# Pairing the row tiles of the K turn through DRAM, and reordering the tail of the batch on ScalarE and VectorE

A Trainium2 kernel in raw Bass, reviewed for correctness before it was run.

## The reference

~~~python
import numpy as np
import jax
import jax.numpy as jnp
def _softmax(x, axis=-1):
    return jax.nn.softmax(x, axis=axis)
def _gelu(x):
    return jax.nn.gelu(x, approximate=True)
def _silu(x):
    return jax.nn.silu(x)
def _sigmoid(x):
    return jax.nn.sigmoid(x)
def _layernorm(x, axis=-1, eps=1e-05):
    m = jnp.mean(x, axis=axis, keepdims=True)
    v = jnp.var(x, axis=axis, keepdims=True)
    return (x - m) / jnp.sqrt(v + eps)
def _scatter_add(tgt, idx, src, axis=0):
    return tgt.at[idx].add(src)
def _segment_sum(src, seg, n):
    return jax.ops.segment_sum(src, seg, n)
kernel_name = 'mk_adj_resnorm_d1_adj_r2_7bb461'
def setup_inputs(seed: int=0):
    np.random.seed(seed)
    _w = jnp.asarray
    def _rec_inputs():
        import jax
        import jax.numpy as jnp
        _gk = jax.random.key(seed)
        x = 7.22e-05 + 1 * jax.random.normal(jax.random.fold_in(_gk, 1), (16, 512, 512), jnp.float32)
        _w = (1.0 + jnp.arange(512, dtype=jnp.float32)) ** (-0.5)
        _w = _w / _w.mean()
        _pij = jnp.clip(0.0078125 * _w[:, None] * _w[None, :], 0.0, 1.0)
        _a = jax.random.uniform(jax.random.fold_in(_gk, 2), (512, 512)) < _pij
        _a = jnp.logical_or(_a, jnp.eye(512, dtype=bool))
        _af = _a.astype(jnp.float32)
        adj = _af
        return (x, adj)
    x, adj = _rec_inputs()
    def _L0_gnn_setup():
        import jax, jax.numpy as jnp
        import numpy as np
        EPS = 1e-08
        def _row_stochastic_causal(A, causal_mask):
            A = A * causal_mask
            deg = jnp.maximum(A.sum(axis=-1, keepdims=True), EPS)
            return A / deg
        key = jax.random.key(seed)
        k = jax.random.split(key, 5)
        B, N, D = (4, 1024, 512)
        s = 1.0 / np.sqrt(D)
        h = jax.random.normal(k[0], (B, N, D), dtype=jnp.float32)
        W_lang = jax.random.normal(k[1], (D, D), dtype=jnp.float32) * s
        W_grav = jax.random.normal(k[2], (D, D), dtype=jnp.float32) * s
        W_V = jax.random.normal(k[3], (D, D), dtype=jnp.float32) * s
        W_O = jax.random.normal(k[4], (D, D), dtype=jnp.float32) * s
        causal_mask = jnp.tril(jnp.ones((N, N), dtype=jnp.float32))
        gate_logit = jnp.zeros((), jnp.float32)
        log_sigma = jnp.zeros((), jnp.float32)
        return {'h': h, 'causal_mask': causal_mask, 'W_lang': W_lang, 'W_grav': W_grav, 'W_V': W_V, 'W_O': W_O, 'gate_logit': gate_logit, 'log_sigma': log_sigma}
    _L0_gnn_all = _L0_gnn_setup()
    _L0_gnn_in = {k: v for k, v in _L0_gnn_all.items() if k in ('W_lang', 'W_grav', 'W_V', 'W_O', 'gate_logit', 'log_sigma')}
    del _L0_gnn_all
    return {'x': x, 'adj': adj, 'L0_gnn_W_lang': _L0_gnn_in['W_lang'], 'L0_gnn_W_grav': _L0_gnn_in['W_grav'], 'L0_gnn_W_V': _L0_gnn_in['W_V'], 'L0_gnn_W_O': _L0_gnn_in['W_O'], 'L0_gnn_gate_logit': _L0_gnn_in['gate_logit'], 'L0_gnn_log_sigma': _L0_gnn_in['log_sigma']}
def reference(x, adj, L0_gnn_W_lang, L0_gnn_W_grav, L0_gnn_W_V, L0_gnn_W_O, L0_gnn_gate_logit, L0_gnn_log_sigma):
    import jax
    import jax.numpy as jnp
    def _L0_gnn_ref(h, causal_mask, W_lang, W_grav, W_V, W_O, gate_logit, log_sigma):
        import jax, jax.numpy as jnp
        import numpy as np
        EPS = 1e-08
        def _row_stochastic_causal(A, causal_mask):
            A = A * causal_mask
            deg = jnp.maximum(A.sum(axis=-1, keepdims=True), EPS)
            return A / deg
        z_l = jnp.einsum('bnd,ed->bne', h, W_lang)
        z_g = jnp.einsum('bnd,ed->bne', h, W_grav)
        v = jnp.einsum('bnd,ed->bne', h, W_V)
        N = h.shape[-2]
        not_eye = 1.0 - jnp.eye(N, dtype=h.dtype)
        zn = z_l / jnp.maximum(jnp.linalg.norm(z_l, axis=-1, keepdims=True), EPS)
        A_l = jnp.maximum(jnp.einsum('bnd,bmd->bnm', zn, zn), 0.0) * not_eye
        sq = jnp.sum(z_g * z_g, axis=-1, keepdims=True)
        d2 = jnp.maximum(sq + jnp.swapaxes(sq, -1, -2) - 2.0 * jnp.einsum('bnd,bmd->bnm', z_g, z_g), 0.0)
        sigma = jnp.exp(log_sigma)
        A_g = jnp.exp(-d2 / (2.0 * sigma * sigma)) * not_eye
        K_l = _row_stochastic_causal(A_l, causal_mask)
        K_g = _row_stochastic_causal(A_g, causal_mask)
        w_l = jax.nn.sigmoid(gate_logit)
        K = w_l * K_l + (1.0 - w_l) * K_g
        out = jnp.einsum('bnm,bmd->bnd', K, v)
        return jnp.einsum('bnd,ed->bne', out, W_O)
    x = _layernorm(x + _L0_gnn_ref(x, adj, L0_gnn_W_lang, L0_gnn_W_grav, L0_gnn_W_V, L0_gnn_W_O, L0_gnn_gate_logit, L0_gnn_log_sigma), axis=-1)
    return x
_drawn_inputs = setup_inputs
def setup_inputs(seed=0):
    import zlib
    import numpy as np
    out = dict(_drawn_inputs(seed))
    spreads = {}
    factors = {}
    for name, (base, spread) in spreads.items():
        noise = np.random.default_rng([zlib.crc32(name.encode()), seed]).standard_normal(out[name].shape)
        drawn = base * np.exp(spread * noise) if base else spread * noise
        out[name] = jnp.asarray(drawn.astype(out[name].dtype))
    for name, factor in factors.items():
        out[name] = (out[name] * factor).astype(out[name].dtype)
    return out
~~~

## The kernel before

This version passed the check below.

Parts that the change does not touch are left out, as marked.

~~~python
from contextlib import ExitStack
import concourse.bass as bass
from concourse import mybir
ALU = mybir.AluOpType
ACT = mybir.ActivationFunctionType
F32 = mybir.dt.float32
F32R = mybir.dt.float32r
P = 128
EPS_DEG = 1e-8
EPS_NORM = 1e-8
EPS_LN = 1e-5
RING = 4
Q = 32
WARM_UP = 10
G_BLOCKS = [(0, 1, 2), (1, 2, 3), (2, 3), (0, 3)]
OFF_BLOCKS = [(i, j) for i in range(4) for j in G_BLOCKS[i] if j != i]
START = [(kind, k) for k in range(4) for kind in ("xT", "wgT")] + [("wlT", k) for k in range(4)]
PROLOGUE = ([("zg", k) for k in range(4)] + [("zl", k) for k in range(3)] + [("wvo", k) for k in range(4)]
            + [("zl", 3)] + [("u", k) for k in range(4)])
BATCH = ([("zg", 1, 0), ("hsq", 0, 0), ("zg", 1, 1), ("zg", 1, 2), ("zg", 1, 3), ("r", 0, 0), ("zl", 1, 0),
          ("zl", 1, 1), ("zl", 1, 2), ("zl", 1, 3), ("u", 1, 0), ("u", 1, 1), ("u", 1, 2), ("u", 1, 3)]
         + [("out", 0, i) for i in range(4)])
LAST = (BATCH[:5] + [BATCH[6], BATCH[5]] + BATCH[7:10]
# ... lines 24 to 27 left out
SPLIT = ("zg", "zl", "u", "kT")
# ... lines 29 to 43 left out
def graph_attention(nc, x, adj, w_lang, w_grav, w_v, w_o, gate_logit, log_sigma, out):
    B, N, D = x.shape
    T = N // P
    QN = P // Q
# ... lines 48 to 56 left out
    with ExitStack() as ctx:
        def sb(name, shape, dt=F32):
            return ctx.enter_context(nc.sbuf_tensor(name, shape, dt))
        def sem(name):
            return ctx.enter_context(nc.semaphore(name))
        def hi_lo(name):
            return sb(name + "_hi", [P, T, D], F32R), sb(name + "_lo", [P, T, D], F32R)
        wgT, wlT, wvo = hi_lo("wgT"), hi_lo("wlT"), hi_lo("wvo")
        xT, zg, zl, kT = hi_lo("xT"), hi_lo("zg"), hi_lo("zl"), hi_lo("kT")
        u = [hi_lo("u_even"), hi_lo("u_odd")]
        xb = sb("xb", [P, T, N])
        whole = sb("whole", [P, 2, N])
        y = sb("y", [P, T, D])
        ag = sb("ag", [P, T, N])
        al = sb("al", [P, T, N])
        mask = sb("mask", [P, T, N])
        mask_r = sb("mask_r", [P, T, N])
# ... lines 74 to 97 left out
        w_l, w_g, sigma2, inv_sigma2 = scal[:, 5:6], scal[:, 6:7], scal[:, 7:8], scal[:, 8:9]
        wg_nat, wl_nat, wo_blocks, wv_nat, wv, woT = al, ag, mask_r, xb, u[1], kT
        y_last = xb
        g_bank = [ctx.enter_context(nc.psum_tensor(f"g_bank{i}", [P, N], F32)) for i in range(T)]
        ring = [ctx.enter_context(nc.psum_tensor(f"ring{i}", [P, N], F32)) for i in range(RING)]
# ... lines 103 to 106 left out
        wl_loaded, wo_loaded, wv_loaded = sem("wl_loaded"), sem("wo_loaded"), sem("wv_loaded")
        adj_loaded, scalars_loaded = sem("adj_loaded"), sem("scalars_loaded")
        start_ready, start_hi, start_evacuated = sem("start_ready"), sem("start_hi"), sem("start_evacuated")
        ident_cleared, ident_ready, mask_ready = sem("ident_cleared"), sem("ident_ready"), sem("mask_ready")
        neg_half_ready, scalar_exps, scalar_step = sem("neg_half_ready"), sem("scalar_exps"), sem("scalar_step")
        wv_hi, wv_split = sem("wv_hi"), sem("wv_split")
        table_loaded = sem("table_loaded")
        whole_transposed, whole_hi, whole_split = sem("whole_transposed"), sem("whole_hi"), sem("whole_split")
        stream_ready, hi_written, evacuated = sem("stream_ready"), sem("hi_written"), sem("evacuated")
        gg_rows, gg_diag, gg_off, gg_full = sem("gg_rows"), sem("gg_diag"), sem("gg_off"), sem("gg_full")
        gg_copied, gl_copied = sem("gg_copied"), sem("gl_copied")
        gl_rows, gl_diag, gl_off, gl_full = sem("gl_rows"), sem("gl_diag"), sem("gl_off"), sem("gl_full")
        r_clamped, r_ready, mask_r_ready = sem("r_clamped"), sem("r_ready"), sem("mask_r_ready")
        first_mask_r_ready = sem("first_mask_r_ready")
        hsq_widened, r_widened = sem("hsq_widened"), sem("r_widened")
        exp_arg, exp_done, ag_masked, ag_scaled = sem("exp_arg"), sem("exp_done"), sem("ag_masked"), sem("ag_scaled")
        al_masked, k_ready = sem("al_masked"), sem("k_ready")
        deg_step = sem("deg_step")
        DEG_G, DEG_ALL = 3, 7
        bn_written, moments, var_ready, rstd_ready, y_done = (
            sem("bn_written"), sem("moments"), sem("var_ready"), sem("rstd_ready"), sem("y_done"))
        k_blocks = sem("k_blocks")
        kT_hi_written = sem("kT_hi_written")
        kT_split = sem("kT_split")
        off_stored = sem("off_stored")
        off_loaded = sem("off_loaded")
        k_turned = nc.dram_tensor("k_turned", [T, P, N], F32).ap()
        k_by_part = k_turned.rearrange("t (b j) (d r) -> t d j b r", j=Q, d=QN)
        k_stored = [sem(f"k_stored{i}") for i in range(T)]
        k_loaded = [sem(f"k_loaded{i}") for i in range(T)]
        off_turned = nc.dram_tensor("off_turned", [2, P, len(OFF_BLOCKS) * P], F32).ap()
        off_by_part = off_turned.rearrange("g (b j) (d r) -> g d j b r", j=Q, d=QN)
        off_wide = off[:, :, :].rearrange("p s n -> p (s n)")
        block = ctx.enter_context(nc.Block())
        def all_batches(engine, batch, last_two):
            per, per_split = len(BATCH), len(splits(BATCH))
            for b in range(B - 2):
                batch(b, b % 2, Stream(BATCH, b * per + n_pro, b * per_split + n_pro, b * per % RING))
            b = B - 2
            last_two(b, Stream(LAST, b * per + n_pro, b * per_split + n_pro, 0))
        @block.sync
        def _(sp):
            def load_blocks(tile, blocks, loaded):
                for a in range(QN):
                    sp.dma_start(tile[a * Q:(a + 1) * Q, :, :].rearrange("j k (c i) -> j k c i", i=Q),
                                 blocks[a]).then_inc(loaded, 16)
            def store_rows(b, rows=y):
                for i in range(T):
                    sp.wait_ge(y_done, b * T + (i + 1))
                    sp.dma_start(out_rows[b][i], rows[:, i, :]).then_inc(stored, 16)
            def load_residual(b):
                sp.wait_ge(stored, b * (16 * T))
                sp.dma_start(y[:, :, :], x_rows[b]).then_inc(y_loaded, 16)
            for k in range(T):
                sp.dma_start(y[:, :, k * P:(k + 1) * P], x_rows[0][:, :, k * P:(k + 1) * P])\
                    .then_inc(x0_loaded[k], 16)
            sp.dma_start(wl_nat[:, :, :], natural(w_lang)).then_inc(wl_loaded, 16)
            sp.dma_start(wv_nat[:, :, :], natural(w_v)).then_inc(wv_loaded, 16)
            load_blocks(wo_blocks, w_o_blocks, wo_loaded)
            sp.dma_start(gate_in, gate_logit.to_broadcast([P, 1])).then_inc(scalars_loaded, 16)
            sp.dma_start(sig_in, log_sigma.to_broadcast([P, 1])).then_inc(scalars_loaded, 16)
            sp.dma_start(mask[:, :, :], natural(adj)).then_inc(adj_loaded, 16)
            sp.wait_ge(wv_split, T)
            load_blocks(xb, x_blocks[1], xb_loaded)
            def turn_off(which, b, rows_done):
                g = ("g", "l").index(which)
                sp.wait_ge(rows_done, b * T + T)
                sp.dma_start(off_turned[g], off_wide).then_inc(off_stored, 16)
                sp.wait_ge(off_stored, b * 32 + (g + 1) * 16)
                for d in range(QN):
                    sp.dma_start(off_wide[d * Q:(d + 1) * Q, :].rearrange("j (b r) -> j b r", b=QN),
                                 off_by_part[g, d]).then_inc(off_loaded, 16)
            def turn_k(b):
                for i in range(T):
                    sp.wait_ge(k_blocks, b * T + (i + 1))
                    sp.dma_start(k_turned[i], ag[:, i, :]).then_inc(k_stored[i], 16)
                    if i:
                        fetch_k(b, i - 1)
                fetch_k(b, T - 1)
            def fetch_k(b, i):
                sp.wait_ge(k_stored[i], b * 16 + 16)
                for d in range(QN):
                    sp.dma_start(al[d * Q:(d + 1) * Q, i, :].rearrange("j (b r) -> j b r", b=QN),
                                 k_by_part[i, d]).then_inc(k_loaded[i], 16)
            def load_x(b):
                sp.wait_ge(whole_transposed, b * T)
                load_blocks(xb, x_blocks[b], xb_loaded)
            def batch(b, parity, stream):
                turn_off("g", b, gg_off)
                load_x(b + 2)
                turn_off("l", b, gl_off)
                if b:
                    load_residual(b)
                turn_k(b)
                store_rows(b)
            def last_two(b, stream):
                load_residual(b)
                sp.wait_ge(whole_transposed, b * T + 2 * T)
                sp.dma_start(y_last[:, :, :], x_rows[b + 1]).then_inc(y_last_loaded, 16)
                store_rows(b)
                store_rows(b + 1, y_last)
            all_batches(sp, batch, last_two)
            sp.wait_ge(stored, 16 * T * B)
        @block.tensor
        def _(pe):
            def claim_bank(n):
                if not isinstance(n, int) or n >= RING:
                    pe.wait_ge(evacuated, n - (RING - 1))
            def transposed(bank, blocks):
                for j, blk in enumerate(blocks):
                    last = nc.tensor.transpose(bank[:, j * P:(j + 1) * P], blk, ident[:, :])
# ... lines 218 to 223 left out
            def product(psum, left, right):
                for k in range(T):
                    last = product_step(psum, left, right, k)
                return last
            def column_block(pair, i):
                return lambda k: tuple(t[:, k, i * P:(i + 1) * P] for t in pair)
            def whole_row(pair):
                return lambda k: tuple(t[:, k, :] for t in pair)
            def project(bank, kind, i):
                if kind == "zg":
                    last = product(bank[:, :], column_block(wgT, i), whole_row(xT))
                elif kind == "zl":
                    last = product(bank[:, :], column_block(wlT, i), whole_row(xT))
                else:
                    last = product(bank[:, :], column_block(xT, i), whole_row(wvo))
                last.then_inc(stream_ready, 1)
            def gram_row(z, i, rows_done):
                step = G_BLOCKS[i][1] - G_BLOCKS[i][0]
                cols = slice(G_BLOCKS[i][0], G_BLOCKS[i][-1] + 1, step)
                psum = g_bank[i][:, :].rearrange("p (c n) -> p c n", n=P)[:, cols, :]
                right = [t[:, :, :].rearrange("p k (c n) -> p k c n", n=P) for t in z]
# ... lines 245 to 253 left out
            def start_tile(kind, k):
                n = START.index((kind, k))
                if n >= T:
                    pe.wait_ge(start_evacuated, n - (T - 1))
                if kind == "xT":
                    pe.wait_ge(x0_loaded[k], 16)
                elif kind == "wgT":
                    pe.wait_ge(wg_loaded[k], 16)
                elif k == 0:
                    pe.wait_ge(wl_loaded, 16)
                src = {"xT": y, "wgT": wg_nat, "wlT": wl_nat}[kind]
                transposed(g_bank[n % T], [src[:, j, k * P:(k + 1) * P] for j in range(T)]).then_inc(start_ready, 1)
            def start_zg_step(k):
                pe.wait_ge(start_evacuated, START.index(("wgT", k)) + 1)
                for i in range(T):
                    last = product_step(ring[i][:, :], column_block(wgT, i), whole_row(xT), k)
                    if k == T - 1:
                        last.then_inc(stream_ready, 1)
# ... lines 272 to 274 left out
            for k in range(1, T - 1):
                start_tile("xT", k + 1)
                start_tile("wgT", k + 1)
                start_zg_step(k)
# ... lines 279 to 297 left out
            class Steps:
# ... lines 299 to 332 left out
                def transpose_k(self, db, i):
                    bank = self.begin(("kT", db, i))
                    pe.wait_ge(k_ready, (self.b + db) * T + (i + 1))
                    transposed(bank, [al[:, i, j * P:(j + 1) * P] for j in range(T)]).then_inc(stream_ready, 1)
                def aggregate(self, db, i, parity, by_dma=False):
                    bank = self.begin(("out", db, i))
# ... lines 339 to 403 left out
        def _(act):
            act.wait_ge(neg_half_ready, 1)
            nc.scalar.activation(gate_1p, neg_half[:, 0:1], ACT.Exp).then_inc(table_loaded, 1)
            for k in range(T):
                act.dma_start(wg_nat[:, :, k * P:(k + 1) * P], natural(w_grav)[:, :, k * P:(k + 1) * P])\
                    .then_inc(wg_loaded[k], 16)
            def split_hi(bank, ready, pair, i):
                act.wait_ge(stream_ready, ready)
                nc.scalar.activation(pair[0][:, i, :], bank[:, :], ACT.Copy).then_inc(hi_written, 1)
            def whole_hi_part(b, k, pair):
                act.wait_ge(whole_transposed, b * T + (k + 1))
                nc.scalar.activation(pair[0][:, k, :], whole[:, k % 2, :], ACT.Copy).then_inc(whole_hi, 1)
            for n, (kind, k) in enumerate(START):
                act.wait_ge(start_ready, n + 1)
                nc.scalar.activation({"xT": xT, "wgT": wgT, "wlT": wlT}[kind][0][:, k, :], g_bank[n % T][:, :],
                                     ACT.Copy).then_inc(start_hi, 1)
            for n, (kind, i) in enumerate(PROLOGUE):
                split_hi(ring[n % RING], n + 1, {"zg": zg, "zl": zl, "wvo": wvo, "u": u[0]}[kind], i)
                if (kind, i) == ("zg", T - 1):
                    act.wait_ge(wv_loaded, 16)
                    for k in range(T):
                        nc.scalar.activation(wv[0][:, k, :], wv_nat[:, k, :], ACT.Copy).then_inc(wv_hi, 1)
                        if k:
                            whole_hi_part(0, k - 1, woT)
                    whole_hi_part(0, T - 1, woT)
                    act.wait_ge(scalars_loaded, 32)
                    nc.scalar.activation(gate_exp, gate_in, ACT.Exp, scale=-1.0).then_inc(scalar_exps, 1)
                    nc.scalar.activation(sigma, sig_in, ACT.Exp).then_inc(scalar_exps, 1)
            for k in range(T):
                whole_hi_part(1, k, xT)
            act.wait_ge(scalar_step, 5)
            class Steps:
                def __init__(self, b, stream):
                    self.b, self.stream = b, stream
                def hi(self, kind, db, i, pair):
                    name = (kind, db, i)
                    split_hi(ring[self.stream.bank(name)], self.stream.upto(name), pair, i)
                def hi_k(self, i):
                    act.wait_ge(k_loaded[i], self.b * (16 * QN) + 16 * QN)
                    nc.scalar.activation(kT[0][:, i, :].rearrange("p (k b i) -> p k b i", k=T, i=Q),
                                         al[:, i, :].rearrange("p (b k i) -> p k b i", k=T, i=Q), ACT.Copy)\
                        .then_inc(kT_hi_written, 1)
                def copy_off(self, db, diag_read, done, row_tiles=range(T)):
                    for i in row_tiles:
                        mine = [s for s, (a, _) in enumerate(OFF_BLOCKS) if a == i]
                        j0 = OFF_BLOCKS[mine[0]][1]
                        act.wait_ge(diag_read, (self.b + db) * T + (i + 1))
                        nc.scalar.activation(off[:, mine[0]:mine[-1] + 1, :],
                                             g_bank[i][:, j0 * P:(j0 + len(mine)) * P]
                                             .rearrange("p (c n) -> p c n", n=P), ACT.Copy).then_inc(done, 1)
                def copy_mirrors(self, which, done, banks):
                    act.wait_ge(off_loaded, self.b * (32 * QN) + (16 * QN) * (("g", "l").index(which) + 1))
                    mirrored = off_wide.rearrange("p (b s i) -> p s b i", b=QN, i=Q)
                    for j in banks:
                        mine = [s for s, (_, c) in enumerate(OFF_BLOCKS) if c == j]
                        i0 = OFF_BLOCKS[mine[0]][0]
                        nc.scalar.activation(
                            g_bank[j][:, i0 * P:(i0 + len(mine)) * P].rearrange("p (s b i) -> p s b i", b=QN, i=Q),
                            mirrored[:, mine[0]:mine[-1] + 1, :, :], ACT.Copy).then_inc(done, 1)
                def widen(self, db, ready, count, col, wide, done):
                    act.wait_ge(ready, count)
                    nc.scalar.activation(wide[:, :, :], col[:, :].unsqueeze(1).to_broadcast([P, P // T, T]),
                                         ACT.Copy).then_inc(done, 1)
                def widen_hsq(self, db):
                    self.widen(db, gg_diag, (self.b + db) * T + T, hsq, hsq_wide, hsq_widened)
                def widen_r(self, db):
                    self.widen(db, r_ready, (self.b + db) + 1, r, r_wide, r_widened)
                def exp(self, db, i):
                    act.wait_ge(exp_arg, (self.b + db) * T + (i + 1))
                    nc.scalar.activation(ag[:, i, :], ag[:, i, :], ACT.Exp, scale=inv_sigma2).then_inc(exp_done, 1)
                def scale_ag(self, db, row_tiles=range(T)):
                    act.wait_ge(deg_step, (self.b + db) * DEG_ALL + DEG_G)
                    for i in row_tiles:
                        nc.scalar.activation(ag[:, i, :], ag[:, i, :], ACT.Copy, scale=scale_g[:, i:i + 1])\
                            .then_inc(ag_scaled, 1)
            def batch(b, parity, stream):
                s = Steps(b, stream)
                s.widen_hsq(0)
                s.hi("zg", 1, 0, zg)
                s.hi("zg", 1, 1, zg)
                s.copy_mirrors("g", gg_copied, range(T))
                s.exp(0, 0)
                s.hi("zg", 1, 2, zg)
                s.exp(0, 1)
                s.exp(0, 2)
                s.exp(0, 3)
                s.widen_r(0)
                s.scale_ag(0, range(2))
                s.hi("zg", 1, 3, zg)
                s.scale_ag(0, range(2, T))
                s.hi("zl", 1, 0, zl)
                s.copy_mirrors("l", gl_copied, range(T))
                for i in range(1, T):
                    s.hi("zl", 1, i, zl)
                for i in range(3):
                    s.hi("u", 1, i, u[1 - parity])
                s.hi_k(0)
                s.hi("u", 1, 3, u[1 - parity])
                s.hi_k(1)
                for k in range(T):
                    whole_hi_part(b + 2, k, xT)
                    if k + 2 < T:
                        s.hi_k(k + 2)
            def last_two(b, stream):
                s = Steps(b, stream)
                s.copy_off(0, gg_diag, gg_off)
                s.widen_hsq(0)
                s.hi("zg", 1, 0, zg)
                s.exp(0, 0)
                s.hi("zg", 1, 1, zg)
                s.exp(0, 1)
                s.exp(0, 2)
                s.hi("zg", 1, 2, zg)
                s.exp(0, 3)
                s.hi("zg", 1, 3, zg)
                s.copy_off(0, gl_diag, gl_off)
                s.widen_r(0)
                s.hi("zl", 1, 0, zl)
                s.hi("zl", 1, 1, zl)
                s.scale_ag(0)
                s.hi("zl", 1, 2, zl)
                s.hi("zl", 1, 3, zl)
                s.hi("u", 1, 0, u[1])
                s.copy_off(1, gg_diag, gg_off, range(T - 1))
                s.hi("kT", 0, 0, kT)
                s.copy_off(1, gg_diag, gg_off, [T - 1])
                s.widen_hsq(1)
                s.hi("kT", 0, 1, kT)
                s.hi("kT", 0, 2, kT)
                s.hi("kT", 0, 3, kT)
# ... lines 534 to 542 left out
                for i in range(1, T):
                    s.hi("kT", 1, i, kT)
            all_batches(act, batch, last_two)
        @block.vector
        def _(dve):
            def split_lo(bank, hi_count, pair, i):
                dve.wait_ge(hi_written, hi_count)
                nc.vector.tensor_tensor(pair[1][:, i, :], bank[:, :], pair[0][:, i, :].bitcast(F32),
                                        ALU.subtract).then_inc(evacuated, 1)
            def whole_transpose(b, k, blocks):
# ... lines 553 to 556 left out
                nc.vector.transpose(whole[:, k % 2, :], blocks[:, k, :]).then_inc(whole_transposed, 1)
            def whole_lo_part(b, k, pair):
                dve.wait_ge(whole_hi, b * T + (k + 1))
                nc.vector.tensor_tensor(pair[1][:, k, :], whole[:, k % 2, :], pair[0][:, k, :].bitcast(F32),
                                        ALU.subtract).then_inc(whole_split, 1)
            def x_transpose(b, k):
                if k == 0:
                    dve.wait_ge(xb_loaded, b * (16 * QN))
                whole_transpose(b, k, xb)
            for n, (kind, k) in enumerate(START):
                pair = {"xT": xT, "wgT": wgT, "wlT": wlT}[kind]
                dve.wait_ge(start_hi, n + 1)
                nc.vector.tensor_tensor(pair[1][:, k, :], g_bank[n % T][:, :], pair[0][:, k, :].bitcast(F32),
                                        ALU.subtract).then_inc(start_evacuated, 1)
            for n, (kind, i) in enumerate(PROLOGUE):
                if (kind, i) == ("u", 2):
                    x_transpose(1, 0)
                    x_transpose(1, 1)
                split_lo(ring[n % RING], n + 1, {"zg": zg, "zl": zl, "wvo": wvo, "u": u[0]}[kind], i)
                if (kind, i) == ("zg", T - 1):
                    dve.wait_ge(wo_loaded, 16 * QN)
                    whole_transpose(0, 0, wo_blocks)
                    whole_transpose(0, 1, wo_blocks)
                    for k in range(T):
                        whole_lo_part(0, k, woT)
                        if k + 2 < T:
                            whole_transpose(0, k + 2, wo_blocks)
# ... lines 584 to 593 left out
            for k in range(T):
                whole_lo_part(1, k, xT)
                if k + 2 < T:
                    x_transpose(1, k + 2)
            dve.wait_ge(scalar_step, 5)
            dve.wait_ge(ident_ready, 1)
            dve.wait_ge(mask_ready, 1)
            class Steps:
                def __init__(self, b, stream):
                    self.b, self.stream = b, stream
                def rows(self, db, i):
                    return (self.b + db) * T + (i + 1)
                def lo(self, kind, db, i, pair):
                    name = (kind, db, i)
                    split_lo(ring[self.stream.bank(name)], self.stream.split_upto(name), pair, i)
                def diagonals(self, db, rows_done, factor, col, done, row_tiles=range(T), turned=None):
                    for i in row_tiles:
# ... lines 611 to 615 left out
                        if turned is not None:
                            mine = [s for s, (a, _) in enumerate(OFF_BLOCKS) if a == i]
                            j0 = OFF_BLOCKS[mine[0]][1]
                            nc.vector.transpose(
                                off_wide.rearrange("p (d s i) -> p s d i", d=QN, i=Q)[:, mine[0]:mine[-1] + 1],
                                g_bank[i][:, j0 * P:(j0 + len(mine)) * P]).then_inc(turned, 1)
                def repeat_row(self, kind, db):
# ... lines 623 to 628 left out
                def exponent(self, db, i, copied=False):
# ... lines 630 to 633 left out
                    nc.vector.scalar_tensor_tensor(
                        out=ag[:, i, :], in0=g_bank[i][:, :], scalar=hsq[:, i:i + 1], in1=row[:, :],
                        op0=ALU.subtract, op1=ALU.subtract).then_inc(exp_arg, 1)
                def exponents_row(self, db):
# ... lines 638 to 642 left out
                def mask_ag(self, db, i):
                    dve.wait_ge(exp_done, self.rows(db, i))
                    nc.vector.scalar_tensor_tensor(
                        out=ag[:, i, :], in0=ag[:, i, :], scalar=1.0, in1=mask[:, i, :],
                        op0=ALU.min, op1=ALU.mult, accum_out=sum_g[:, i:i + 1]).then_inc(ag_masked, 1)
                def scale_of_ag(self, db):
# ... lines 649 to 663 left out
                def mask_al(self, db, i, copied=False):
# ... lines 665 to 676 left out
                    nc.vector.scalar_tensor_tensor(
                        out=al[:, i, :], in0=g_bank[i][:, :], scalar=0.0, in1=mask_r[:, i, :],
                        op0=ALU.max, op1=ALU.mult, accum_out=sum_l[:, i:i + 1]).then_inc(al_masked, 1)
                def scale_of_al(self, db, first=0, end=T, earlier=0):
                    dve.wait_ge(al_masked, self.rows(db, end - 1))
                    step = (self.b + db) * DEG_ALL + (earlier * (DEG_ALL - DEG_G))
                    c = slice(first, end)
                    nc.vector.tensor_tensor(deg[:, 2, c], sum_l[:, c], r[:, c], ALU.mult).then_inc(deg_step, 1)
                    dve.wait_ge(deg_step, step + 4)
# ... lines 686 to 692 left out
                def combine(self, db, i):
                    dve.wait_ge(ag_scaled, self.rows(db, i))
                    nc.vector.scalar_tensor_tensor(
                        out=al[:, i, :], in0=al[:, i, :], scalar=scale_l[:, i:i + 1], in1=ag[:, i, :],
                        op0=ALU.mult, op1=ALU.add).then_inc(k_ready, 1)
                def turn_k(self, i):
                    dve.wait_ge(k_ready, self.rows(0, i))
                    nc.vector.transpose(ag[:, i, :].rearrange("p (d k i) -> p k d i", d=QN, i=Q), al[:, i, :])\
                        .then_inc(k_blocks, 1)
                def lo_k(self, i):
                    dve.wait_ge(kT_hi_written, self.rows(0, i))
                    nc.vector.tensor_tensor(kT[1][:, i, :].rearrange("p (k b i) -> p k b i", k=T, i=Q),
                                            al[:, i, :].rearrange("p (b k i) -> p k b i", k=T, i=Q),
                                            kT[0][:, i, :].bitcast(F32).rearrange("p (k b i) -> p k b i", k=T, i=Q),
                                            ALU.subtract).then_inc(kT_split, 1)
                def y(self, db):
                    return y_last if db else y
                def residual(self, db, i):
                    name, y_b = ("out", db, i), self.y(db)
                    if i == 0:
# ... lines 713 to 717 left out
                    nc.vector.tensor_tensor(y_b[:, i, :], ring[self.stream.bank(name)][:, :], y_b[:, i, :], ALU.add)\
                        .then_inc(evacuated, 1)
                def row_sums(self, db, i):
                    y_b = self.y(db)
                    dve.wait_ge(evacuated, self.stream.upto(("out", db, i)))
                    nc.vector.bn_stats(bn[:, i, :], y_b[:, i, :]).then_inc(bn_written, 1)
                def statistics(self, db, i):
                    dve.wait_ge(mask_ready, 1)
                    dve.wait_ge(bn_written, self.rows(db, i))
                    nc.vector.bn_aggr(mv[:, i, :], bn[:, i, :]).then_inc(moments, 1)
                    dve.wait_ge(moments, self.rows(db, i))
                    nc.vector.tensor_scalar_add(var_eps[:, i:i + 1], mv[:, i, 1:2], EPS_LN).then_inc(var_ready, 1)
                def normalise(self, db, i):
                    dve.wait_ge(rstd_ready, self.rows(db, i))
                    nc.vector.tensor_scalar(self.y(db)[:, i, :], self.y(db)[:, i, :], mv[:, i, 0:1], rstd[:, i:i + 1],
                                            ALU.subtract, ALU.mult).then_inc(y_done, 1)
            def batch(b, parity, stream):
# ... lines 735 to 747 left out
                s.diagonals(0, gl_rows, 1.0, nsq, gl_diag, [1], turned=gl_off)
                s.mask_ag(0, 3)
                s.diagonals(0, gl_rows, 1.0, nsq, gl_diag, [2], turned=gl_off)
                s.scale_of_ag(0)
                s.diagonals(0, gl_rows, 1.0, nsq, gl_diag, [3], turned=gl_off)
                s.clamp_norms(0)
                s.lo("zg", 1, 3, zg)
                s.repeat_row("r", 0)
                s.lo("zl", 1, 0, zl)
                s.mask_al(0, 0, copied=True)
                s.mask_al(0, 1)
                s.lo("zl", 1, 1, zl)
                s.mask_al(0, 2)
                s.mask_al(0, 3)
                s.scale_of_al(0)
                s.combine(0, 0)
                s.lo("zl", 1, 2, zl)
                s.turn_k(0)
                s.combine(0, 1)
                s.combine(0, 2)
                s.turn_k(1)
                s.combine(0, 3)
                s.turn_k(2)
                s.lo("zl", 1, 3, zl)
                s.turn_k(3)
                s.lo("u", 1, 0, u_next)
                s.lo("u", 1, 1, u_next)
                s.lo_k(0)
                s.lo("u", 1, 2, u_next)
                s.lo_k(1)
                x_transpose(b + 2, 0)
                s.lo("u", 1, 3, u_next)
                for i in range(T):
                    if i + 1 < T:
                        x_transpose(b + 2, i + 1)
                    whole_lo_part(b + 2, i, xT)
                    s.residual(0, i)
                    s.row_sums(0, i)
                    if i + 2 < T:
                        s.lo_k(i + 2)
                    s.statistics(0, i)
                    if i:
                        s.normalise(0, i - 1)
                s.normalise(0, T - 1)
            def last_two(b, stream):
                s = Steps(b, stream)
                s.diagonals(0, gg_rows, 0.5, hsq, gg_diag)
                s.lo("zg", 1, 0, zg)
                s.exponents_row(0)
                for i in range(T):
                    s.exponent(0, i)
                s.lo("zg", 1, 1, zg)
                s.mask_ag(0, 0)
                s.mask_ag(0, 1)
                s.lo("zg", 1, 2, zg)
                s.mask_ag(0, 2)
                s.lo("zg", 1, 3, zg)
                s.mask_ag(0, 3)
                s.scale_of_ag(0)
                s.diagonals(0, gl_rows, 1.0, nsq, gl_diag)
                s.clamp_norms(0)
                s.lo("zl", 1, 0, zl)
                s.repeat_row("r", 0)
                s.lo("zl", 1, 1, zl)
                s.lo("zl", 1, 2, zl)
                s.mask_al(0, 0)
                s.mask_al(0, 1)
                s.lo("zl", 1, 3, zl)
                s.mask_al(0, 2)
                s.mask_al(0, 3)
# ... lines 818 to 824 left out
                s.lo("kT", 0, 1, kT)
                s.residual(0, 0)
                s.row_sums(0, 0)
                s.exponents_row(1)
                s.exponent(1, 0)
# ... lines 830 to 833 left out
                s.exponent(1, 3)
                s.statistics(0, 0)
                s.mask_ag(1, 0)
                s.residual(0, 1)
                s.row_sums(0, 1)
                s.mask_ag(1, 1)
                s.normalise(0, 0)
                s.statistics(0, 1)
                s.mask_ag(1, 2)
                s.diagonals(1, gl_rows, 1.0, nsq, gl_diag)
                s.clamp_norms(1)
                s.mask_ag(1, 3)
                s.scale_of_ag(1)
                s.normalise(0, 1)
                s.residual(0, 2)
                s.repeat_row("r", 1)
                s.scale_first_mask(1)
# ... lines 851 to 855 left out
                s.mask_al(1, 2)
                s.row_sums(0, 2)
                s.lo("u", 1, 2, u[1])
                s.mask_al(1, 3)
# ... lines 860 to 864 left out
                s.combine(1, 3)
                s.residual(0, 3)
                s.lo("kT", 1, 1, kT)
                s.row_sums(0, 3)
                s.statistics(0, 2)
                s.statistics(0, 3)
                s.normalise(0, 2)
                s.normalise(0, 3)
                for i in range(T):
                    s.residual(1, i)
                    s.row_sums(1, i)
                    if i + 2 < T:
                        s.lo("kT", 1, i + 2, kT)
                    s.statistics(1, i)
                    if i:
                        s.normalise(1, i - 1)
                s.normalise(1, T - 1)
            all_batches(dve, batch, last_two)
        @block.gpsimd
# ... lines 884 to 924 left out
_INS = ["x", "adj", "L0_gnn_W_lang", "L0_gnn_W_grav", "L0_gnn_W_V", "L0_gnn_W_O", "L0_gnn_gate_logit",
        "L0_gnn_log_sigma"]
def kernel(**inputs):
# ... lines 928 to 933 left out
    for name in _INS:
# ... lines 935 to 938 left out
        args.append(nc.dram_tensor(f"in_{name}_dram", a.shape, _mybir.dt.from_np(a.dtype), kind="ExternalInput").ap())
    shape = arrays["in_x_dram"].shape
    args.append(nc.dram_tensor("out_0_dram", shape, _mybir.dt.float32, kind="ExternalOutput").ap())
# ... lines 942 to 945 left out
~~~

## The change

The turn of K through DRAM now moves two row tiles per DMA. Each batch issues two stores and eight fetches in place of four and sixteen, with one `k_stored` and one `k_loaded` semaphore per pair. ScalarE and VectorE then split all of K's transposed row tiles in one run. The next input's block transposes move ahead of that run, into the time the DMAs take, and the layernorm steps of the current batch are interleaved with the remaining transposes and splits.

~~~diff
--- before.py
+++ after.py
@@ -130,11 +130,11 @@
         kT_split = sem("kT_split")
         off_stored = sem("off_stored")
         off_loaded = sem("off_loaded")
         k_turned = nc.dram_tensor("k_turned", [T, P, N], F32).ap()
-        k_by_part = k_turned.rearrange("t (b j) (d r) -> t d j b r", j=Q, d=QN)
-        k_stored = [sem(f"k_stored{i}") for i in range(T)]
-        k_loaded = [sem(f"k_loaded{i}") for i in range(T)]
+        k_by_part = k_turned.rearrange("t (b j) (d r) -> d j (t b) r", j=Q, d=QN)
+        k_stored = [sem(f"k_stored{h}") for h in range(T // 2)]
+        k_loaded = [sem(f"k_loaded{h}") for h in range(T // 2)]
         off_turned = nc.dram_tensor("off_turned", [2, P, len(OFF_BLOCKS) * P], F32).ap()
         off_by_part = off_turned.rearrange("g (b j) (d r) -> g d j b r", j=Q, d=QN)
         off_wide = off[:, :, :].rearrange("p s n -> p (s n)")
         block = ctx.enter_context(nc.Block())
@@ -176,19 +176,18 @@
                 for d in range(QN):
                     sp.dma_start(off_wide[d * Q:(d + 1) * Q, :].rearrange("j (b r) -> j b r", b=QN),
                                  off_by_part[g, d]).then_inc(off_loaded, 16)
             def turn_k(b):
-                for i in range(T):
-                    sp.wait_ge(k_blocks, b * T + (i + 1))
-                    sp.dma_start(k_turned[i], ag[:, i, :]).then_inc(k_stored[i], 16)
-                    if i:
-                        fetch_k(b, i - 1)
-                fetch_k(b, T - 1)
-            def fetch_k(b, i):
-                sp.wait_ge(k_stored[i], b * 16 + 16)
-                for d in range(QN):
-                    sp.dma_start(al[d * Q:(d + 1) * Q, i, :].rearrange("j (b r) -> j b r", b=QN),
-                                 k_by_part[i, d]).then_inc(k_loaded[i], 16)
+                for h in range(T // 2):
+                    pair = slice(2 * h, 2 * h + 2)
+                    sp.wait_ge(k_blocks, b * T + (2 * h + 2))
+                    sp.dma_start(k_turned[pair].rearrange("t p n -> p t n"), ag[:, pair, :]).then_inc(k_stored[h], 16)
+                for h in range(T // 2):
+                    pair = slice(2 * h, 2 * h + 2)
+                    sp.wait_ge(k_stored[h], b * 16 + 16)
+                    for d in range(QN):
+                        sp.dma_start(al[d * Q:(d + 1) * Q, pair, :].rearrange("j t (b r) -> j (t b) r", b=QN),
+                                     k_by_part[d, :, 2 * h * QN:(2 * h + 2) * QN, :]).then_inc(k_loaded[h], 16)
             def load_x(b):
                 sp.wait_ge(whole_transposed, b * T)
                 load_blocks(xb, x_blocks[b], xb_loaded)
             def batch(b, parity, stream):
@@ -438,9 +437,9 @@
                 def hi(self, kind, db, i, pair):
                     name = (kind, db, i)
                     split_hi(ring[self.stream.bank(name)], self.stream.upto(name), pair, i)
                 def hi_k(self, i):
-                    act.wait_ge(k_loaded[i], self.b * (16 * QN) + 16 * QN)
+                    act.wait_ge(k_loaded[i // 2], self.b * (16 * QN) + 16 * QN)
                     nc.scalar.activation(kT[0][:, i, :].rearrange("p (k b i) -> p k b i", k=T, i=Q),
                                          al[:, i, :].rearrange("p (b k i) -> p k b i", k=T, i=Q), ACT.Copy)\
                         .then_inc(kT_hi_written, 1)
                 def copy_off(self, db, diag_read, done, row_tiles=range(T)):
@@ -498,13 +497,12 @@
                 for i in range(3):
                     s.hi("u", 1, i, u[1 - parity])
                 s.hi_k(0)
                 s.hi("u", 1, 3, u[1 - parity])
-                s.hi_k(1)
+                for i in range(1, T):
+                    s.hi_k(i)
                 for k in range(T):
                     whole_hi_part(b + 2, k, xT)
-                    if k + 2 < T:
-                        s.hi_k(k + 2)
             def last_two(b, stream):
                 s = Steps(b, stream)
                 s.copy_off(0, gg_diag, gg_off)
                 s.widen_hsq(0)
@@ -771,24 +769,36 @@
                 s.lo("zl", 1, 3, zl)
                 s.turn_k(3)
                 s.lo("u", 1, 0, u_next)
                 s.lo("u", 1, 1, u_next)
+                x_transpose(b + 2, 0)
+                x_transpose(b + 2, 1)
                 s.lo_k(0)
                 s.lo("u", 1, 2, u_next)
-                s.lo_k(1)
-                x_transpose(b + 2, 0)
                 s.lo("u", 1, 3, u_next)
-                for i in range(T):
-                    if i + 1 < T:
-                        x_transpose(b + 2, i + 1)
-                    whole_lo_part(b + 2, i, xT)
-                    s.residual(0, i)
-                    s.row_sums(0, i)
-                    if i + 2 < T:
-                        s.lo_k(i + 2)
-                    s.statistics(0, i)
-                    if i:
-                        s.normalise(0, i - 1)
+                for i in range(1, T):
+                    s.lo_k(i)
+                whole_lo_part(b + 2, 0, xT)
+                s.residual(0, 0)
+                x_transpose(b + 2, 2)
+                s.row_sums(0, 0)
+                whole_lo_part(b + 2, 1, xT)
+                s.statistics(0, 0)
+                x_transpose(b + 2, 3)
+                s.residual(0, 1)
+                s.normalise(0, 0)
+                s.row_sums(0, 1)
+                whole_lo_part(b + 2, 2, xT)
+                s.statistics(0, 1)
+                whole_lo_part(b + 2, 3, xT)
+                s.residual(0, 2)
+                s.normalise(0, 1)
+                s.row_sums(0, 2)
+                s.statistics(0, 2)
+                s.residual(0, 3)
+                s.normalise(0, 2)
+                s.row_sums(0, 3)
+                s.statistics(0, 3)
                 s.normalise(0, T - 1)
             def last_two(b, stream):
                 s = Steps(b, stream)
                 s.diagonals(0, gg_rows, 0.5, hsq, gg_diag)
~~~

## The check

The check is the build for the chip, then a run in the instruction-level simulator with its race detector on. The run must end, and the outputs must be finite and agree with the reference within bounds. The ways it can end:

A. it passes
B. a data race: two accesses to the same memory (SBUF, PSUM or DRAM) that nothing orders, a PSUM bank conflict among them
C. a semaphore race: a wait that different increments can meet, or an increment or clear that is not ordered with a wait and can change what the wait sees
D. deadlock or hang: instructions wait on each other for ever, whether the build finds the cycle, the simulator stops, or the run times out
E. NaN or inf turns up in an output or on the way
F. wrong values: finite, but they differ from the reference by more than the check allows
G. a read of memory that was never written or still holds another tile's data, or an access out of bounds
H. the build refuses the kernel: no space, an operand or instruction that the hardware rules do not allow, or a check of the builder such as low-precision accumulation
I. the chip stops the program with an error

## The review, before the run

**Layout of the paired DMAs.** `k_turned` is [4, 128, 512]. In `"t (b j) (d r) -> d j (t b) r"` the stride of `b` is 32·512 = 16384 with count 4. The stride of `t` is 65536 = 4·16384, so `(t b)` merges into one dimension of 16.
- The slice `2 * h * QN:(2 * h + 2) * QN` selects 8 of these, giving a source of [32, 8, 128].
- The destination `"j t (b r) -> j (t b) r"` has strides 512 and 128 with four `b`, so it also merges to [32, 8, 128].
- Element (d, j, t, b, r) goes from `k_turned[t, 32b+j, 128d+r]` to `al[32d+j, t, 128b+r]`, exactly as before.
- The store is [128, 2, 512] on both sides. Partitions stay in dim 0.

**DRAM order.** Each pair is stored, then `sp.wait_ge(k_stored[h], b * 16 + 16)`, then fetched. Store h=1 may still run during fetch h=0. That fetch ends at element 7·16384 + 31·512 + 511 = 131071, and the store begins at 131072, so they are disjoint.

For the next batch's store, `k_blocks` is raised by VectorE after the earlier `lo_k`. That follows `kT_hi_written`, which follows ScalarE's wait on `k_loaded`. Both halves are covered, because `lo_k(3)` precedes the next batch.

**`al` and `ag`.** The fetch overwrites `al[pair]` after `k_blocks >= b*T + 2h+2`, so both `turn_k` reads are finished. `ag[pair]` is rewritten only in the next batch, behind `lo_k`, whose chain includes `k_stored[h]`. While store h=0 reads `ag[0:2]`, `turn_k(2)` writes another row tile.

**Counts.** `k_stored[h]` gains 16 per batch. `k_loaded[h]` gains 4·16 = 64, and `hi_k` waits for b·64+64, the full total, so no partial completions can satisfy it. Both tiles of a pair wait for the same value. The next increments come only after `lo_k` of both tiles.

**`whole`, two slots.** The new order is transposes 0, 1, then lo 0, transpose 2, lo 1, transpose 3, lo 2, lo 3. Slot `k % 2` is always released by lo k−2 before transpose k. This is the same sequence the prologue uses for `x_transpose(1, ...)`, so the elided guard in `whole_transpose` already serves it. The early transposes reuse slots that the previous input finished with, and `xb_loaded` is waited for at k = 0. SP issues `load_x(b + 2)` before `turn_k(b)`.

**`xT`.** ScalarE writes it after `hi("u", 1, 3)`, whose `stream_ready` wait proves the last projection has read it. VectorE's part waits on `whole_hi`.

**Deadlock.**
- `lo_k(0)` needs `hi_k(0)`, which needs `k_loaded[0]`. SP now issues both stores first, so this needs `k_blocks >= b*T+4`. `turn_k(3)` is earlier on VectorE than `lo("u", 1, 0)`, so this is met.
- ScalarE's `hi_k(1..3)` need only fetches. `whole_hi_part(b + 2, 2)` waits for transpose 2, which follows `residual(0, 0)`.
- That residual needs out(0,0), which needs `kT_split` and freed banks, all supplied earlier. No cycle appears.

**PSUM ring.** `evacuated` still advances u0..u3, out0..out3, so bank claims do not change.

**Layernorm tail.** Residual, row_sums, statistics and normalise each appear for all four tiles, in order. `row_sums` waits on `evacuated`, `statistics` on `bn_written` and `moments`, `normalise` on `rstd_ready`. The VectorE page of the Trainium skill says program order alone does not make a same-engine read-after-write safe; these waits supply the ordering.

**Numerics.** The arithmetic and the operands of each operation are the same; only the schedule moves.

**Least trusted place.** `normalise(0, 0)` now precedes `statistics(0, 1)`. If the elided GpSimd code took variances in pairs during ordinary batches, that would hang. `last_two` already runs `normalise(0, 0)` before `statistics(0, 1)`, and `var_ready` and `rstd_ready` count per tile, so a per-tile loop is strongly indicated. Next is the builder's acceptance of the merged `(t b)` groups, whose strides are exact.

Chances: A 91, B 2, C 1, D 2.5, E 0.3, F 1, G 0.5, H 1.5, I 0.2.

Forecast: A

## The result

The version passed the check. It also gave the right result on a Trainium2 chip.

## Which parts matter

Each of these was run through the same check:

- the change without its part at lines 134 to 136 (from `k_by_part = k_turned.rearrange("t (b j) (d r) -> t d j b r", j=Q, d=QN`) of the kernel before: was refused by the build ("AssertionError: in_.size() = 16384, out.size() = 32768 in_.shape = (4, 8, 4, 128), out.shape = (32, 8, 128) /   line 207, in _: all_batches(sp, batch, last_two) /   line 144, in all_batches: batch(b, b % 2, Stream(BATCH, b * per + n_pro, b * per_split + n_pro, b * per % RING))")
- the change without its part at lines 180 to 190 (from `for i in range(T):`) of the kernel before: was refused by the build ("AssertionError: in_.size() = 2048, out.size() = 16384 in_.shape = (16, 128), out.shape = (32, 4, 128) /   line 144, in all_batches: batch(b, b % 2, Stream(BATCH, b * per + n_pro, b * per_split + n_pro, b * per % RING)) /   line 200, in batch: turn_k(b)")
- the change without its part at lines 442 to 442 (from `act.wait_ge(k_loaded[i], self.b * (16 * QN) + 16 * QN)`) of the kernel before: was refused by the build ("IndexError: list index out of range /   line 543, in _: all_batches(act, batch, last_two) /   line 144, in all_batches: batch(b, b % 2, Stream(BATCH, b * per + n_pro, b * per_split + n_pro, b * per % RING))")

## Why

**The paired layout is the same transfer in fewer pieces.** `"t (b j) (d r) -> d j (t b) r"` merges `t` and `b` exactly, because the stride of `t` (65536) is four times the stride of `b` (16384). The slice `2 * h * QN:(2 * h + 2) * QN` then takes eight blocks, and source and destination are both [32, 8, 128].

The runs with a part left out decide how tightly the pieces are bound:
- With the old view and the old semaphore lists kept, the build refused (4, 8, 4, 128) against (32, 8, 128).
- With the old `turn_k` and `fetch_k` kept, it refused (16, 128) against (32, 4, 128).
- With the old wait in `hi_k` kept, `k_loaded[i]` ran past its list of two and the build stopped with an IndexError.

Each of these slips is caught by shape or list length, before any race could arise.

**Store against its source.** `sp.wait_ge(k_blocks, b * T + (2 * h + 2))` counts both `turn_k` transposes of the pair. With `2 * h + 1` the store could read `ag[:, 2h+1, :]` while VectorE was still writing it (not run).

**Fetch against store.** `sp.wait_ge(k_stored[h], b * 16 + 16)` stands before the four fetches of that pair. Store 1 may still be in flight during fetch 0. Fetch 0 ends at element 131071 of `k_turned` and store 1 begins at 131072, so they share no bytes.

**Fetch against reader.** Four DMAs raise `k_loaded[h]` by 64 per batch, and `hi_k` waits for `b * 64 + 64`. That is the whole total, and the next batch's fetches wait for `k_blocks`, which VectorE raises only after `lo_k` of both tiles, so no mixture of partial completions meets it. A lower threshold would not prove that all four had landed (not run).

**The two slots of `whole`.** VectorE now runs transposes 0 and 1, then low part 0, transpose 2, low part 1, transpose 3. Low part k waits for ScalarE's high part of the same k, so both readers of slot `k % 2` come before transpose k+2 in the chain. Lines 553 to 556, inside `whole_transpose`, where a guard would stand, are left out of the print.

**ScalarE and VectorE in step.** ScalarE runs `hi_k(1..3)` and then the `whole_hi_part` loop. VectorE runs `lo_k(1..3)` and only later transpose 2. If the `whole_hi_part` loop stood first on ScalarE, ScalarE would stop at part 2, with `hi_k(1)` behind it. VectorE would stop at `lo_k(1)`, with transpose 2 behind it. Neither could move (not run).

**The input buffer.** The early transposes need `xb_loaded`. SP issues `load_x(b + 2)` before `turn_k(b)`, and its wait on `whole_transposed` counts no transpose of the new input, so that load does not depend on anything VectorE does after those transposes.

**What is not settled.** No run left out the ScalarE reordering or the VectorE tail. Their safety rests on reading the waits and on the pass as a whole. The TensorE `batch`, the waits inside `residual` and the code that raises `rstd_ready` are not printed. No timing is shown, so whether the change is faster is open.

## On a chip

The version gave the right result on a Trainium2 chip, though one right result does not cover every DMA timing. The page "DMA: Bandwidth & Descriptors" of the Trainium skill says that a DMA's engines finish independently, so a shared semaphore proves landing only at its full count; the code waits for all 64 increments of `k_loaded[h]`.

## The review in hindsight

The forecast was right. The steps that decided it were numeric: the merged stride 65536 = 4·16384, the boundary 131071 against 131072 between fetch 0 and store 1, and 4·16 = 64 increments against a wait for 64. The merged `(t b)` group, ranked second among the doubtful places, was accepted by the build.

The least trusted place was `normalise(0, 0)` ahead of `statistics(0, 1)`. The review answered it with the same order already standing in `last_two`, which is a fair argument when the other engine's loop is left out.

One check was thin. The transposes of `xb` move earlier, and `load_x` and the `y_last` load are released by `whole_transposed`. The review noted `xb_loaded` but did not count these waits. They hold: `load_x(b + 2)` needs (b+2)·T, which is every transpose of the previous input, and the `y_last` load needs B·T, which is all of them.

## What to carry to other kernels

When several DMAs are merged into one, check four things together: the strides of the merged dimension, the byte ranges of neighbouring transfers still in flight, the new producer count before the store, and the new semaphore total at each reader. A view with its semaphore lists, the DMA loop and the reader's wait have to change as one; here each of the three left behind alone was refused by the build. When steps move on two engines that feed each other, write both orders side by side and look for a step on each that stands ahead of what the other needs. If several DMAs in flight together share a semaphore, wait for their full sum, and check that no later DMA can raise it before they have all landed.
